# A change to a kernel

A Trainium2 kernel in raw Bass. Each change is traced through the code before it is run; then its result is given, and at the end why.

## The inputs

The reference program's inputs, by name, type and shape:

~~~text
L0_attn_hidden_states: float32 [2, 1024, 256]
L0_attn_Wqkv_w: float32 [4096, 256]
L0_attn_Wqkv_b: float32 [4096]
L0_attn_lambda_q1: float32 [128]
L0_attn_lambda_k1: float32 [128]
L0_attn_lambda_q2: float32 [128]
L0_attn_lambda_k2: float32 [128]
L0_attn_subln_w: float32 [256]
L0_attn_out_w: float32 [256, 2048]
L0_attn_out_b: float32 [256]
L0_ffn_W1: float32 [1024, 256]
L0_ffn_W2: float32 [256, 1024]
L0_ffn_W3: float32 [1024, 256]
L1_attn_Wq: float32 [256, 256]
L1_attn_bq: float32 [256]
L1_attn_Wk: float32 [256, 256]
L1_attn_bk: float32 [256]
L1_attn_Wv: float32 [256, 256]
L1_attn_bv: float32 [256]
L1_attn_Wo: float32 [256, 256]
L1_attn_bo: float32 [256]
L1_ffn_w12: float32 [8, 256, 256]
L1_ffn_w3: float32 [8, 256, 128]
L1_ffn_router_w: float32 [8, 256]
L1_ffn_expert_bias: float32 [8]
L1_ffn_sw1: float32 [1024, 256]
L1_ffn_sw2: float32 [1024, 256]
L1_ffn_sw3: float32 [256, 1024]
~~~

## The kernel

This version passes the check below. Parts that the changes do not touch are left out, as marked.

~~~python
from contextlib import ExitStack
import numpy as np
import concourse.bass as bass
from concourse import mybir
F32 = mybir.dt.float32
F32R = mybir.dt.float32r
BF16 = mybir.dt.bfloat16
ACT = mybir.ActivationFunctionType
ALU = mybir.AluOpType
AX = mybir.AxisListType
P = 128
B, T, HID = 2, 1024, 256
NT = T // P
KC = HID // P
HALF = 512
# ... lines 16 to 23 left out
UNITS0 = 12
SPLIT_STEPS = (8, 9, 10, 11)
# ... lines 26 to 34 stand in the diff
CH_F0, CH_SHARED, CH_ROUTED = 8, 8, 8
EXPERTS = 8
# ... lines 37 to 42 left out
def program(nc, d, ctx):
    def sem(name):
        return ctx.enter_context(nc.semaphore(name))
    def sb(name, shape, dt=F32, scope=ctx):
        return scope.enter_context(nc.sbuf_tensor(name, shape, dt))
    ps = [ctx.enter_context(nc.psum_tensor(f"ps{i}", [P, 2 * HALF], F32)) for i in range(4)]
    ring = [ps[0][:, 0:HALF], ps[0][:, HALF:], ps[1][:, 0:HALF], ps[1][:, HALF:]]
    xt_bank = [ps[2][:, 0:HALF], ps[2][:, HALF:], ps[3][:, 0:HALF], ps[3][:, HALF:]]
    X = sb("X", [P, NT, HID])
# ... lines 52 to 59 stand in the diff
    bb = sb("bb", [P, 4])
    rsel = sb("rsel", [P, 32])
    rbias = sb("rbias", [P, EXPERTS])
    first = sb("first", [P, EXPERTS])
# ... lines 64 to 73 left out
    with ExitStack() as s:
        mask_raw = sb("mask_raw", [P, P], F32, s)
# ... lines 76 to 85 left out
    with ExitStack() as s:
# ... lines 87 to 96 left out
        with ExitStack() as r:
            ramp = sb("ramp", [HEADS1, T], F32, r)
            ramp_hl = sb("ramp_hl", [HEADS1, 2, T], F32R, r)
            ones = sb("ones", [HEADS1, T], F32, r)
            zeros = sb("zeros", [2, T], F32, r)
        E1 = [sb(f"E1_{i}", [P, T], F32, s) for i in range(2)]
        E2 = [sb(f"E2_{i}", [P, T], F32, s) for i in range(2)]
        PT_h = [sb(f"PT_h{i}", [P, T], F32R, s) for i in range(2)]
        PT_l = [sb(f"PT_l{i}", [P, T], F32R, s) for i in range(2)]
# ... lines 106 to 113 left out
        On = [sb(f"On{i}", [P, 2, E0], F32, s) for i in range(2)]
        OT_h = [sb(f"OT_h{i}", [P, 4, P], F32R, s) for i in range(2)]
# ... lines 116 to 121 stand in the diff
    Wv_l = sb("Wv_l", [P, 2, KC, HID], F32R, s)
    Rw_raw = sb("Rw_raw", [P, KC, P], F32, s)
    Rw_h = sb("Rw_h", [P, KC, P], F32R, s)
    Rw_l = sb("Rw_l", [P, KC, P], F32R, s)
    Fw_raw = [sb(f"Fw_raw{i}", [P, FFN_COLS], F32, s) for i in range(2)]
    Wb_raw = sb("Wb_raw", [P, KC, 4 * P], F32, s)
# ... lines 128 to 137 stand in the diff
        LG = Hf[0]
        sc = sb("sc", [P, NT, EXPERTS], F32, s)
        sel = sb("sel", [P, NT, EXPERTS], F32, s)
        ta = sb("ta", [P, NT, EXPERTS], F32, s)
        tb = sb("tb", [P, NT, EXPERTS], F32, s)
        comb_oh = sb("comb_oh", [P, 2, NT, EXPERTS], F32, s)
        comb, oh = comb_oh[:, 0], comb_oh[:, 1]
        tm = sb("tm", [P, NT], F32, s)
# ... lines 146 to 160 stand in the diff
    w2_in = sem("w2_in")
    x_in = sem("x_in")
# ... lines 163 to 173 left out
    pre_dve = sem("pre_dve")
# ... lines 175 to 243 left out
    filled = sem("filled")
# ... lines 245 to 251 left out
    rows_ready = sem("rows_ready")
    rows_out = sem("rows_out")
# ... lines 254 to 260 stand in the diff
    nm_both = sem("nm_both")
    nm_hi = sem("nm_hi")
    nm_lo = sem("nm_lo")
    nt_ps = sem("nt_ps")
    n_done = sem("n_done")
    t_ready = sem("t_ready")
    t_used = sem("t_used")
    pv1_done = sem("pv1_done")
    ots_done = [sem("ots_done0"), sem("ots_done1")]
# ... lines 270 to 280 left out
    def tile(i, n=P):
# ... lines 282 to 288 stand in the diff
        return ps[2 if alone and t % 2 else 3][:, HALF:]
    def root_cols(a, half):
        return a.rearrange("p (h t) -> p h t", h=2)[:, :, tile(half, NT // 2)]
    def v_bank(t):
        return ps[3 - t % 2][:, HALF:HALF + E0]
# ... lines 294 to 300 left out
    def out0(s, late):
# ... lines 302 to 304 left out
        if not NT <= s < NT + NT // 2:
# ... lines 306 to 325 stand in the diff
                body(q, False)
        else:
            body(0, False)
        body(n - 1, True)
# ... lines 330 to 336 stand in the diff
        return kb, max(half, kb * P), half + HALF
    LN_B = 4 * NT
    UNITS_IT = UNITS0 + NT
# ... lines 340 to 345 stand in the diff
        def load_wa(g):
            sp.dma_start(Wa_raw[:], d["wa"][g]).then_inc(wa_in, 16)
        def load_ba(g):
            sp.dma_start(ba[:], d["ba"][g]).then_inc(ba_in, 16)
# ... lines 350 to 369 stand in the diff
            sp.dma_start(Fw_raw[j % 2][:, 0:2 * KC * P], d["fa"][c]).then_inc(fw_in[j % 2], 16)
# ... lines 371 to 373 left out
        sp.dma_start(w2a[:], d["w2"]).then_inc(w2_in, 16)
# ... lines 375 to 377 left out
        for t, src in ((ident, "ident"), (mask_raw, "mask"), (bb, "bb"), (rsel, "rsel"), (subln, "subln")):
            sp.dma_start(t[:], d[src]).then_inc(const_in, 16)
        for t, src in ((rows_bc, "rows"), (lam_in, "lam"), (rbias, "rbias"), (first, "first")):
            sp.dma_start(t[:], d[src].partition_broadcast(P)).then_inc(const_in, 16)
# ... lines 382 to 386 left out
        for r in range(2):
            sp.dma_start(d["krows"][:, r], ones[:]).then_inc(rows_out, 16)
        sp.dma_start(d["krows"][:, 2:4], ramp_hl[:].bitcast(F32)).then_inc(rows_out, 16)
        sp.dma_start(d["qrows"][0:2], zeros[:]).then_inc(rows_out, 16)
        sp.dma_start(d["qrows"][2:4], ones[0:2]).then_inc(rows_out, 16)
        sp.wait_ge(w2_out, 16)
        sp.wait_ge(rows_out, 80)
        with sp.Fori(0, B) as b:
# ... lines 395 to 407 left out
            sp.dma_start(Wv_raw[:], d["wvo"]).then_inc(wv_in, 16)
            sp.dma_start(Rw_raw[:], d["rw"]).then_inc(rw_in, 16)
            sp.dma_start(Wb_raw[:], d["wb"]).then_inc(wb_in, 16)
# ... lines 411 to 416 left out
            for c in range(2, CH_SHARED):
                if c == QUAD:
# ... lines 419 to 421 left out
                    for e in range(EXPERTS):
                        src = d["combs"].rearrange("(t e) p -> e t p", e=EXPERTS)[e]
                        sp.dma_start(comb_bc[:, e], src.partition_broadcast(P)).then_inc(comb_in, 16)
# ... lines 425 to 429 left out
            for q in range(STORES):
                sp.wait_ge(ln_done, LN_B * b + LN_B - NT + (q + 1) * (NT // STORES))
                t = slice(q * (NT // STORES), (q + 1) * (NT // STORES))
                sp.dma_start(d["out"][b].rearrange("(t p) n -> p t n", p=P)[:, t], X[:, t]).then_inc(out_done, 16)
        sp.wait_ge(out_done, 16 * STORES * B + 1)
    @block.tensor
    def _(pe):
# ... lines 437 to 485 left out
        def attn0_group(b, g, out, last):
# ... lines 487 to 495 left out
            def scores(n):
# ... lines 497 to 501 left out
                for m in range(2):
                    if n >= 1:
                        pe.wait_ge(exp_done[m], STEPS0 * it + n)
# ... lines 505 to 511 stand in the diff
                i = n % NT
                if n < NT:
                    pe.wait_ge(v_lo, NT * it + n + 1)
                pe.wait_ge(pt_lo, STEPS0 * it + n + 1)
                if n >= 1:
                    pe.wait_ge(o_done, STEPS0 * it + n)
                for kb in range(i + 1):
                    mm = pass3(pe, ps[3][:, 0:E0], PT_h[n % 2][:, tile(kb)], PT_l[n % 2][:, tile(kb)], V_h[:, kb, :], V_l[:, kb, :],
                               kb == 0, kb == i)
                mm.then_inc(pv_done, 1)
            def transpose_p(n):
# ... lines 523 to 527 left out
                for kb in range(n % NT + 1):
# ... lines 529 to 620 left out
                mm = pass3(pe, ring[n % 2], Wb_h[:, c, w], Wb_l[:, c, w], XT_h[:, c, x], XT_l[:, c, x], c == 0, c == KC - 1)
            mm.then_inc(u_mm, 1)
# ... lines 623 to 638 stand in the diff
            for i in range(4):
                mm = nc.tensor.transpose(ps[3][:, tile(i)], nmax1_cols[:, 4 * h + i, :].bitcast(F32), ident[:])
# ... lines 641 to 667 stand in the diff
                for half in range(2):
                    pe.wait_ge(ots_done[half], H + 2)
                for t in range(NT):
                    mm = nc.tensor.matmul(ps[3][:, HALF + tile(t, 32).start:HALF + tile(t, 32).stop], OTs[:, tile(t)], rsel[:],
                                          start=True, stop=True)
                mm.then_inc(o_ps, 1)
            for kind, n in slot1(h):
                if kind == "a":
                    score_piece(b, h + 1, n)
                elif kind == "t":
                    score_piece_t(n)
                elif kind == "n":
# ... lines 680 to 690 stand in the diff
                for c in range(KC):
                    for r in range(2):
                        mm = nc.tensor.transpose(xt_bank[j][:, c * 2 * P + r * P:c * 2 * P + (r + 1) * P],
                                                 O1[:, 2 * j + r, tile(c)], ident[:])
# ... lines 695 to 716 left out
        def router_weights(b):
            pe.wait_ge(rt_dve, R_B * b + R_B)
            nc.tensor.transpose(ps[0][:, 0:P], comb_oh[:].rearrange("p a t e -> p (a t e)"), ident[:]).then_inc(ct_ps, 1)
        for h in range(2):
            transpose_x(0, 0, h)
        pe.wait_ge(pre_dve, 8)
# ... lines 723 to 727 left out
        with pe.Fori(0, B) as b:
# ... lines 729 to 732 left out
            pe.wait_ge(pre_dve, 13)
# ... lines 734 to 741 left out
            for kind, n in FIRST1:
# ... lines 743 to 747 left out
                elif kind == "V":
                    values1(b, n)
                elif kind == "a":
                    if n == PIECES1 - 1:
                        pe.wait_ge(o_zero, b + 1)
                        pe.wait_ge(v1_done, NT * b + NT)
# ... lines 754 to 760 stand in the diff
            ffn(b, 1, CH_F0, CH_SHARED + CH_ROUTED)
            for h in range(2):
                transpose_x(b + 1, 0, h)
    @block.scalar
    def _(act):
        def x_parts(b, k, h):
            for j in (2 * h, 2 * h + 1):
                act.wait_ge(xt_ps, LN_B // 2 * b + 4 * k + j + 1)
                nc.scalar.copy(XT_h[:, :, tile(j, 2 * P)], xt_bank[j].rearrange("p (c n) -> p c n", c=KC)).then_inc(xt_hi, 1)
# ... lines 770 to 772 left out
        def split_wa(it, i):
            if i == 0:
                act.wait_ge(wa_in, 16 * it + 16)
                q = slice(2 * D0, UNITS0 // 2 * D0)
# ... lines 777 to 779 left out
            nc.scalar.copy(Wa_h[part], Wa_raw[part]).then_inc(wa_hi, 1)
# ... lines 781 to 784 left out
        def take0(it, u):
            if u < UNITS0:
                act.wait_ge(pj_mm, UNITS_IT * it + u + 1)
                dst = K_h[:, u // 2, tile(u % 2, HALF)] if u < 4 else \
                    Q_h[:, (u - 4) // 4, (u - 4) // 2 % 2, tile(u % 2, HALF)]
                nc.scalar.activation(dst, ring[u % 4], ACT.Identity, bias=ba[:, u // 2:u // 2 + 1]).then_inc(pj_hi, 1)
        def out_root(it, half):
            act.wait_ge(or_var, 2 * it + half + 1)
            nc.scalar.activation(root_cols(orms[:, 1], half), root_cols(orms[:, 0], half), ACT.Sqrt).then_inc(or_act, 1)
        def out_high(it, t, alone=False):
# ... lines 795 to 797 left out
            nc.scalar.copy(OT_h[t % 2][:], out_bank(t, alone).rearrange("p (c n) -> p c n", c=4)).then_inc(ot_hi, 1)
        def attn0_group(b, g, out, last):
# ... lines 800 to 804 left out
            def high(n):
# ... lines 806 to 809 left out
                nc.scalar.copy(PT_h[n % 2][:, 0:w], ps[2][:, 0:w]).then_inc(pt_hi, 1)
            def squares(n):
                act.wait_ge(o_done, STEPS0 * it + n + 1)
                act.wait_ge(sq_done, STEPS0 * it + n + 1)
                nc.scalar.activation(sq_junk[:].unsqueeze(1), O[:, n % NT, bass.ds(g % 2 * 2 + n // NT, 1), :], ACT.Square,
                                     accum_out=ssq[:, bass.ds(g % 2 * STEPS0 + n, 1)]).then_inc(sq_done, 1)
            for s in range(STEPS0):
# ... lines 817 to 821 left out
                for m, e in ((0, E1[s % 2]), (1, E2[s % 2])):
# ... lines 823 to 825 left out
                    nc.scalar.activation(e[:, 0:w], ps[m][:, 0:w], ACT.Exp, bias=nmax[:, s % 4, m:m + 1],
                                         accum_out=lsum[:, s % 4, m:m + 1]).then_inc(exp_done[m], 1)
                for t in v_tiles(s):
                    act.wait_ge(pj_dve, UNITS_IT * it + UNITS0 + t + 1)
                    nc.scalar.copy(V_h[:, t, :], O[:, t, bass.ds(g % 2 * 2 + 1, 1), :]).then_inc(v_hi, 1)
# ... lines 831 to 837 left out
            for kind, n in tail0(last):
# ... lines 839 to 848 left out
                elif kind == "v":
                    if n == STEPS0 - 2:
# ... lines 851 to 853 left out
                        nc.scalar.copy(Wo_h[:], Wo_raw[:]).then_inc(wo_hi, 1)
# ... lines 855 to 865 left out
        def ffn_split(b, c, j):
            cc = b * CHUNKS + c
            act.wait_ge(fw_in[j % 2], b * (CHUNKS * 16) + (c + (2 - j % 2)) * 16)
            nc.scalar.copy(Fw_h[j][:], Fw_raw[j % 2][:]).then_inc(fw_hi, 1)
        def ffn(b, c0, chunks, routed_from):
            def body(q, last, routed=False):
                for j in range(QUAD):
# ... lines 873 to 877 left out
                    for h in range(2):
                        act.wait_ge(gate_mm, 2 * cc + h + 1)
                        act.wait_ge(gu_used, 2 * cc + h + 1)
                        nc.scalar.activation(silu_g[h][:], ps[2 + h][:, 0:HALF], ACT.Silu).then_inc(silu_done, 1)
                        if routed:
                            act.wait_ge(hm_done, 2 * (b * EXPERTS + (c - (CH_F0 + CH_SHARED))) + h + 1)
                        else:
                            act.wait_ge(gu_used, 2 * cc + h + 3)
                        nc.scalar.copy(H_h[j % 2][:, tile(h, HALF)], Hf[j % 2][:, tile(h, HALF)]).then_inc(h_hi, 1)
            if routed_from is None:
                quads(act, chunks // QUAD, body)
            else:
                with act.Fori(0, (routed_from - c0) // QUAD) as q:
                    body(q, False)
                for q in range((routed_from - c0) // QUAD, chunks // QUAD):
                    body(q, q == chunks // QUAD - 1, True)
        def split_wb(it):
            act.wait_ge(wb_in, 16 * it + 16)
            nc.scalar.copy(Wb_h[:], Wb_raw[:]).then_inc(wb_hi, 1)
        def project1(b, n):
            r, h = unit1(n)
            act.wait_ge(u_mm, 8 * b + n + 1)
            nc.scalar.activation(QK_h[:, r, tile(h, HALF)], ring[n % 2], ACT.Identity, bias=bb[:, r:r + 1]).then_inc(u_hi, 1)
        def max_rows(b, h, half):
            rows = slice(h % 2 * SLOT1 + MAX_ROW, h % 2 * SLOT1 + MAX_ROW + 2)
            act.wait_ge(nt_ps, 2 * (HEADS1 * b + h) + half + 1)
            nc.scalar.copy(QS[rows, h // 2 % PAIRS1, tile(half, HALF)], ps[3][rows, 0:HALF]).then_inc(n_done, 1)
        def attn1_head(b, h):
            H = HEADS1 * b + h
# ... lines 907 to 916 stand in the diff
                elif kind == "c" and n == 0:
                    act.wait_ge(pv1_done, 3 * H + 1 + 3)
                    nc.scalar.copy(OTs[:, 0:HALF], ps[2][:, 0:HALF]).then_inc(ots_done[0], 1)
        def attn1_out(b):
            for j in range(NT // 2):
                act.wait_ge(o1t_ps, 4 * b + j + 1)
                nc.scalar.copy(O1T_h[:, :, tile(j, 2 * P)],
                               xt_bank[j].rearrange("p (c n) -> p c n", c=KC)).then_inc(o1t_hi, 1)
        def router(b):
            act.wait_ge(lg_t, b + 1)
            nc.scalar.activation(ta[:], ps[1][:].rearrange("p (t n) -> p t n", t=NT)[:, :, 0:EXPERTS], ACT.Exp,
                                 scale=-1.0).then_inc(sig_exp, 1)
# ... lines 929 to 937 left out
        act.wait_ge(pre_dve, 13)
        nc.scalar.activation(lam_exp[:], lam_sum[:], ACT.Exp).then_inc(pre_act, 1)
        with act.Fori(0, B) as b:
# ... lines 941 to 952 left out
            nc.scalar.copy(Wv_h[:], Wv_raw[:]).then_inc(wv_hi, 1)
# ... lines 954 to 957 left out
            for kind, n in FIRST1:
                if kind == "U":
# ... lines 960 to 966 stand in the diff
            attn1_out(b)
# ... lines 968 to 978 left out
    def _(dve):
# ... lines 980 to 985 left out
        def residual(b, k, t, y):
            nc.vector.tensor_tensor(X[:, t, :], y, X[:, t, :], ALU.add).then_inc(z_done, 1)
        def stats(b, k, t):
            dve.wait_ge(z_done, LN_B * b + NT * k + t + 1)
            nc.vector.bn_stats(st[:, t, :], X[:, t, :]).then_inc(ln_st, 1)
# ... lines 991 to 1018 left out
        def take0(it, u):
            h, l = (K_h, K_l) if u < 4 else (Q_h, Q_l)
            at = (slice(None), u // 2) if u < 4 else (slice(None), (u - 4) // 4, (u - 4) // 2 % 2)
# ... lines 1022 to 1026 left out
        def out_mean(it, g, half):
            dve.wait_ge(sq_done, STEPS0 * it + (STEPS0 if half else STEPS0 - NT // 2) + 1)
            nc.vector.tensor_scalar(root_cols(orms[:, 0], half), root_cols(ssq[:, bass.ds(g % 2 * STEPS0, STEPS0)], half),
                                    1.0 / E0, EPS, ALU.mult, ALU.add).then_inc(or_var, 1)
        def out_rstd(it, half):
            dve.wait_ge(or_act, 2 * it + half + 1)
            nc.vector.reciprocal(root_cols(orstd[:], half), root_cols(orms[:, 1], half)).then_inc(or_done, 1)
            dve.wait_ge(or_done, 2 * it + half + 1)
# ... lines 1035 to 1045 left out
        def attn0_group(b, g, out, last):
            it = b * GROUPS0 + g
            def project_out(s, late):
                for kind, t in out0(s, late) if out else ():
# ... lines 1050 to 1053 left out
                    else:
                        dve.wait_ge(y_mm, NT * (it - 1) + t + 1)
                        nc.vector.tensor_tensor(X[:, t, :], ring[t % 2 * 2 + 1][:, 0:HID], X[:, t, :],
                                                ALU.add).then_inc(y_added, 1)
# ... lines 1058 to 1069 left out
            def output(n):
                dve.wait_ge(pv_done, STEPS0 * it + n + 1)
                nc.vector.tensor_scalar(O[:, n % NT, bass.ds(g % 2 * 2 + n // NT, 1), :],
                                        ps[3][:, 0:E0].unsqueeze(1), rsum[:, n % 8, 0:1], None,
                                        ALU.mult).then_inc(o_done, 1)
            for s in range(STEPS0):
# ... lines 1076 to 1086 left out
                for m in range(2):
                    dve.wait_ge(s_ready[m], STEPS0 * it + s + 1)
                    nc.vector.tensor_reduce(nmax[:, s % 4, m:m + 1], ps[m][:, 0:(s % NT + 1) * P], AX.X, ALU.max,
                                            negate=True).then_inc(nmax_ready[m], 1)
                for t in v_tiles(s):
                    dve.wait_ge(pj_mm, UNITS_IT * it + UNITS0 + t + 1)
                    nc.vector.tensor_tensor(O[:, t, bass.ds(g % 2 * 2 + 1, 1), :], v_bank(t).unsqueeze(1),
                                            bva[:].unsqueeze(1), ALU.add).then_inc(pj_dve, 1)
# ... lines 1095 to 1123 left out
        def ffn(b, layer, c0, chunks, routed):
            if not routed:
# ... lines 1126 to 1128 left out
                nc.vector.memset(ps[1][:], 0.0).then_inc(y_zero, 1)
                if layer == 1:
                    dve.wait_ge(ct_ps, b + 1)
                    nc.vector.tensor_copy(combT[:], ps[0][0:NT * EXPERTS, 0:P]).then_inc(ct_copy, 1)
                    dve.wait_ge(ct_copy, b + 1)
                    nc.vector.memset(ps[0][:, 0:HALF], 0.0).then_inc(y_zero, 1)
            with dve.Fori(0, chunks // QUAD) as q:
                for j in range(QUAD):
                    c = q * QUAD + (c0 + j)
                    cc = b * CHUNKS + c
                    for h in range(2):
# ... lines 1140 to 1145 left out
                        if routed:
                            dve.wait_ge(gu_used, 2 * cc + h + 3)
                            dve.wait_ge(comb_in, EXPERTS * 16 * b + EXPERTS * 16)
                            nc.vector.tensor_tensor(Hf[j % 2][:, n], Hf[j % 2][:, n],
                                                    comb_bc[:, bass.ds(q * QUAD + j, 1), tile(h, 4)]
                                                    .rearrange("p e t n -> p (e t n)"), ALU.mult).then_inc(hm_done, 1)
        def ffn_out(b, k, c_end):
            def bank(t):
# ... lines 1154 to 1157 left out
            add_norm(b, k, bank, lambda t: ring[t // 2][:, tile(t % 2, HID)])
        def project1(b, n):
            r, h = unit1(n)
            dve.wait_ge(u_hi, 8 * b + n + 1)
            nc.vector.scalar_tensor_tensor(out=QK_l[:, r, tile(h, HALF)], in0=ring[n % 2], scalar=bb[:, r:r + 1],
                                           in1=QK_h[:, r, tile(h, HALF)].bitcast(F32), op0=ALU.add,
                                           op1=ALU.subtract).then_inc(u_lo, 1)
        def row_max(H, k):
# ... lines 1166 to 1173 stand in the diff
            tiles = tile(h, 4)
            dve.wait_ge(a_used, PIECES1 * H + k + 3)
            if h == 1:
                nc.vector.tensor_tensor(nmax1[:, tiles], nmax1_part[:, 0], nmax1_part[:, 1], ALU.min).then_inc(nm_both, 1)
                dve.wait_ge(nm_both, H + 1)
            full = nmax1[:, tiles].unsqueeze(2).to_broadcast([P, 4, 2])
            high, low = (nmax1_cols[:, tiles, MAX_ROW + i::SLOT1] for i in range(2))
            nc.vector.tensor_copy(high, full).then_inc(nm_hi, 1)
            dve.wait_ge(nm_hi, 2 * H + h + 1)
            nc.vector.tensor_tensor(low, full, high.bitcast(F32), ALU.subtract).then_inc(nm_lo, 1)
        def attn1_head(b, h):
            H = HEADS1 * b + h
            def output(h):
                H = HEADS1 * b + h
                summed = ps[3][:, HALF:HALF + NT * 32].rearrange("p (t e) -> p t e", t=NT)
                dve.wait_ge(o_ps, H + 1)
                nc.vector.reciprocal(rsum1[:], summed[:, :, D1]).then_inc(rs1_done, 1)
                dve.wait_ge(rs1_done, H + 1)
                nc.vector.tensor_tensor(O1[:, :, tile(h, D1)], summed[:, :, 0:D1],
                                        rsum1[:].unsqueeze(2).to_broadcast([P, NT, D1]), ALU.mult).then_inc(o1_done, 1)
            for kind, n in slot1(h):
# ... lines 1195 to 1206 stand in the diff
                n = tile(j, 2 * P)
                nc.vector.tensor_tensor(O1T_l[:, :, n], xt_bank[j].rearrange("p (c n) -> p c n", c=KC),
# ... lines 1209 to 1212 left out
        def router(b):
            for h in range(2):
                dve.wait_ge(lg_mm, 2 * b + h + 1)
                nc.vector.tensor_copy(LG[:, tile(h, HALF)], ps[0][:, tile(h, HALF)]).then_inc(lg_copy, 1)
            dve.wait_ge(sig_exp, b + 1)
            done = [0]
            def then(ins):
                done[0] += 1
                ins.then_inc(rt_dve, 1)
                dve.wait_ge(rt_dve, R_B * b + done[0])
# ... lines 1223 to 1245 left out
            assert done[0] == R_B
        dve.wait_ge(w2_in, 32)
        src, dst = w2a, w2b
        for n, h in enumerate((1, 2, 4)):
            v, o = (a[:].rearrange("p (g r h) n -> p g r (h n)", r=2, h=h) for a in (src, dst))
            nc.vector.tensor_tensor(o[:, :, 0], v[:, :, 0], v[:, :, 1], ALU.add).then_inc(pre_dve, 1)
            nc.vector.tensor_tensor(o[:, :, 1], v[:, :, 0], v[:, :, 1], ALU.subtract).then_inc(pre_dve, 1)
            dve.wait_ge(pre_dve, 2 + 2 * n)
            src, dst = dst, src
# ... lines 1255 to 1257 left out
        nc.vector.tensor_copy(hada[:], hada_raw[:]).then_inc(pre_dve, 1)
        nc.vector.tensor_copy(w2_h[:], src[:]).then_inc(pre_hi, 1)
        dve.wait_ge(pre_hi, 1)
# ... lines 1261 to 1268 stand in the diff
                                           accum_out=lam_sum[:, k:k + 1]).then_inc(pre_dve, 1)
        nc.vector.tensor_scalar(subln[:], subln[:], 1.0 - LAMBDA_INIT, None, ALU.mult)
        dve.wait_ge(pre_act, 1)
        nc.vector.scalar_tensor_tensor(out=neglam[:], in0=lam_exp[:, 1:2], scalar=-LAMBDA_INIT, in1=lam_exp[:, 0:1],
                                       op0=ALU.add, op1=ALU.subtract).then_inc(pre_dve, 1)
        dve.wait_ge(pre_dve, 14)
# ... lines 1275 to 1280 left out
        with dve.Fori(0, B) as b:
# ... lines 1282 to 1288 left out
            attn0_group(b, GROUPS0 - 1, True, True)
            attn0_out(b)
# ... lines 1291 to 1297 stand in the diff
                        x_parts(b, 2, 1)
                    project1(b, n)
                elif kind == "V":
                    dve.wait_ge(v1_mm, NT * b + n + 1)
                    nc.vector.tensor_tensor(Vs[:, n, :, 0:D1], ring[2 + n % 2][:, 0:HID].rearrange("p (h e) -> p h e", h=HEADS1),
                                            rows_bc[:, 2, :].rearrange("p (h e) -> p h e", h=HEADS1),
                                            ALU.add).then_inc(v1_done, 1)
                    if n == 0:
# ... lines 1306 to 1312 stand in the diff
            router(b)
# ... lines 1314 to 1319 left out
    def _(pool):
        def low(dst, full, high):
            return nc.gpsimd.tensor_tensor(dst, full, high.bitcast(F32), ALU.subtract)
        def split_wa(it, i):
            pool.wait_ge(wa_hi, 4 * it + i + 1)
            part = (slice(None), i // 2, tile(i % 2, PROJ0 // 2))
            low(Wa_l[part], Wa_raw[part], Wa_h[part]).then_inc(wa_lo, 1)
        def attn0_group(b, g, last):
            it = b * GROUPS0 + g
            for n in range(STEPS0):
# ... lines 1330 to 1336 left out
                nc.gpsimd.tensor_tensor(e1, e1, e2, ALU.add).then_inc(p_ready, 1)
# ... lines 1338 to 1372 left out
        def add_bias(src, row):
            nc.gpsimd.tensor_tensor(X[:], src[:], rows_bc[:, row, :].unsqueeze(1).to_broadcast([P, NT, HID]),
                                    ALU.add).then_inc(xb_done, 1)
        def ffn(b, c0, chunks):
            def body(q, last):
                for j in range(QUAD):
                    c = q * QUAD + (c0 + j)
                    if not (last and j == QUAD - 1):
                        ffn_split(b, c + 1, (j + 1) % QUAD)
                    for h in range(2):
                        n = tile(h, HALF)
                        pool.wait_ge(h_hi, 2 * (b * CHUNKS + c) + h + 1)
# ... lines 1385 to 1391 stand in the diff
            low(Wb_l[:], Wb_raw[:], Wb_h[:]).then_inc(wb_lo, 1)
# ... lines 1393 to 1396 left out
        for free in (a_used, t_used):
            pool.sem_inc(free, 2)
        pool.sem_inc(pv1_done, 3)
        for free in (*ots_done, o1_done):
# ... lines 1401 to 1406 left out
        with pool.Fori(0, B) as b:
# ... lines 1408 to 1412 left out
                attn0_group(b, g, False)
# ... lines 1414 to 1419 stand in the diff
            pool.wait_ge(xt_ps, LN_B // 2 * b + 12)
            add_bias(X, 1)
# ... lines 1422 to 1426 left out
def kernel(**inputs):
# ... lines 1428 to 1431 left out
    def rows(w):
        return w.T.reshape(-1, P, w.shape[0]).transpose(1, 0, 2)
# ... lines 1434 to 1481 left out
    d["krows"] = nc.dram_tensor("krows", (HEADS1, 4, T), F32, kind="Internal").ap()
    d["qrows"] = nc.dram_tensor("qrows", (4, T), F32, kind="Internal").ap()
    d["combs"] = nc.dram_tensor("combs", (NT * EXPERTS, P), F32, kind="Internal").ap()
# ... lines 1485 to 1487 left out
~~~

## The check

Each version is built for the chip and then run in the instruction-level simulator with its race detector on. The run must end, and the outputs must be finite and agree with the reference within bounds. A version can fail by a data race, a semaphore race, a deadlock, NaN or inf, wrong values, a read of memory that it has not written, or a refusal by the build. The simulator fills memory that was never written with NaN and refuses most reads of bytes that still belong to an earlier tile.

## Change 1, to the kernel above

~~~diff
--- before.py
+++ after.py
@@ -26,9 +26,10 @@
 STEPS0 = 2 * NT
 HEADS1, D1 = 16, 16
 SLOT1 = 64
-ROWS1 = 52
+LOW_K1 = 48
 PAIRS1 = 4
-STACK_LOADS = 8
+BUFS1 = 4
+STACK_LOADS = 4
 PIECES1 = 12
 MAX_ROW = 32
 SCALE1 = float(D1 ** -0.5)
@@ -52,8 +53,8 @@
     XT_h = sb("XT_h", [P, KC, T], F32R)
     XT_l = sb("XT_l", [P, KC, T], F32R)
     ident = sb("ident", [P, P])
-    ident_bf = sb("ident_bf", [P, P], BF16)
-    mask_bf = sb("mask_bf", [P, P], BF16)
+    ident_r = sb("ident_r", [P, P], F32R)
+    mask_r = sb("mask_r", [P, P], F32R)
     rows_bc = sb("rows_bc", [P, 3, HID])
     subln = sb("subln", [P, KC])
     eps_col = sb("eps_col", [P, 1])
@@ -116,6 +117,7 @@
         OT_l = [sb(f"OT_l{i}", [P, 4, P], F32R, s) for i in range(2)]
     s = ctx
     Vs = sb("Vs", [P, NT, HEADS1, 32], F32, s)
+    causal = sb("causal", [P, HALF], BF16, s)
     nmax1_cols = sb("nmax1_cols", [P, NT, P], F32R, s)
     Wv_raw = sb("Wv_raw", [P, 2, KC, HID], F32, s)
     Wv_h = sb("Wv_h", [P, 2, KC, HID], F32R, s)
@@ -128,10 +130,10 @@
     Wb_h = sb("Wb_h", [P, KC, 4 * P], F32R, s)
     Wb_l = sb("Wb_l", [P, KC, 4 * P], F32R, s)
     with ExitStack() as s:
+        comb_bc = sb("comb_bc", [P, EXPERTS, NT, P], F32, s)
         Fw_h = [sb(f"Fw_h{i}", [P, FFN_COLS], F32R, s) for i in range(QUAD)]
         Fw_l = [sb(f"Fw_l{i}", [P, FFN_COLS], F32R, s) for i in range(QUAD)]
         silu_g = [sb(f"silu_g{i}", [P, HALF], F32, s) for i in range(2)]
-        comb_bc = sb("comb_bc", [P, EXPERTS, NT, P], F32, s)
         Hf = [sb(f"Hf{i}", [P, T], F32, s) for i in range(2)]
         H_h = [sb(f"H_h{i}", [P, T], F32R, s) for i in range(2)]
         H_l = [sb(f"H_l{i}", [P, T], F32R, s) for i in range(2)]
@@ -146,15 +148,16 @@
         combT = sb("combT", [NT * EXPERTS, P], F32, s)
         Xn = sb("Xn", [P, NT, HID], F32, s)
     with ExitStack() as s:
+        QS = sb("QS", [P, BUFS1, T], F32R, s)
+        KS = sb("KS", [P, PAIRS1, T], F32R, s)
         QK_h = sb("QK_h", [P, 4, T], F32R, s)
         QK_l = sb("QK_l", [P, 4, T], F32R, s)
-        QS = sb("QS", [P, PAIRS1, T], F32R, s)
-        KS = sb("KS", [P, PAIRS1, T], F32R, s)
         PT = sb("PT", [P, PIECES1, HALF], F32, s)
         nmax1 = sb("nmax1", [P, NT], F32, s)
         nmax1_part = sb("nmax1_part", [P, 2, NT // 2], F32, s)
         rsum1 = sb("rsum1", [P, NT], F32, s)
-        OTs = sb("OTs", [P, T], F32, s)
+        OTs = Wv_raw[:].rearrange("p a c n -> p (a c n)")
+        masked = Wb_raw
         O1 = sb("O1", [P, NT, HID], F32, s)
         O1T_h, O1T_l = QS[:, 0:KC], QS[:, KC:2 * KC]
     const_in = sem("const_in")
@@ -254,7 +257,8 @@
     u_mm = sem("u_mm")
     u_hi = sem("u_hi")
     u_lo = sem("u_lo")
-    stack_in = [sem(f"stack_in{i}") for i in range(2 * PAIRS1)]
+    ks_in = [sem(f"ks_in{i}") for i in range(PAIRS1)]
+    qs_in = [sem(f"qs_in{i}") for i in range(BUFS1)]
     o_zero = sem("o_zero")
     a_ready = sem("a_ready")
     a_used = sem("a_used")
@@ -282,7 +286,7 @@
         return slice(i * n, (i + 1) * n)
     def key_span(i):
         w = (i + 1) * P
-        return [(a, min(max(w, a + 2 * P), a + HALF)) for a in range(0, w, HALF)]
+        return [(a, min(w, a + HALF)) for a in range(0, w, HALF)]
     def v_tiles(s):
         return (2 * s, 2 * s + 1) if s < 2 else (s + 2,) if s + 2 < NT else ()
     def out_bank(t, alone):
@@ -306,20 +310,20 @@
             return []
         return [("t", i) for i in (t + late,) if i < NT] + [("y", t - 1 + late)]
     def slot1(h):
-        order = """t0 t1 a0 a1 o0 t2 a2 a3 n1 t3 a4 a5 t4 t5 v0 t6 a6 a7 t7 n0 t8 a8 a9 t9 v1 t10 a10 t11 a11
-                   v2 c0 c1""".split()
+        order = """t0 a0 t1 a1 n1 w2 a2 t2 a3 t3 a4 a5 c1 t4 a6 t5 v0 a7 o0 t6 n0 a8 t7 c0 t8 a9 t9 v1 a10 t10 a11
+                   t11""".split()
         tokens = [(x.rstrip("0123456789"), int(x.lstrip("abcdefghijklmnopqrstuvwxyz"))) for x in order]
         if h == 0:
-            tokens.remove(("o", 0))
+            tokens = [t for t in tokens if t[0] not in ("w", "o") and t != ("c", 1)]
         if h == HEADS1 - 1:
-            tokens = [t for t in tokens if t[0] != "a" and t != ("n", 0)] + [("end", 0)]
+            tokens = [t for t in tokens if t[0] != "a" and t != ("n", 0)]
+        if h == HEADS1:
+            tokens = [("w", 2), ("c", 1), ("o", 0)]
         return tokens
     FIRST1 = [(x.rstrip("0123456789"), int(x.lstrip("abcdefghijklmnopqrstuvwxyzVU"))) for x in
               """U0 U1 V0 V1 U2 U3 V2 V3 U4 U5 V4 V5 U6 U7 V6 V7 a0 a1 a2 a3 a4 a5 a6 a7 a8 a9 n0 a10 a11""".split()]
     def unit1(n):
         return 2 * (n // 4) + n % 2, n // 2 % 2
-    def slot_rows(h, n=ROWS1):
-        return slice(h % 2 * SLOT1, h % 2 * SLOT1 + n)
     def quads(eng, n, body):
         if n > 2:
             with eng.Fori(0, n - 1) as q:
@@ -330,7 +334,7 @@
     def a_piece(k):
         i, a = (k, 0) if k < 4 else (4 + (k - 4) // 2, (k - 4) % 2 * HALF)
         z = min((i + 1) * P, a + HALF)
-        return i, a, z, max(z, a + 2 * P)
+        return i, a, z, z
     def t_piece(k):
         kb = k % 4 + (4 if k >= 8 else 0)
         half = 0 if k < 4 else HALF
@@ -340,6 +344,7 @@
     R_B = 20
     STORES = 4
     CONSTS = 9
+    FILLS = 8
     block = ctx.enter_context(nc.Block())
     @block.sync
     def _(sp):
@@ -350,20 +355,28 @@
             sp.dma_start(bva[:], d["bva"][g].partition_broadcast(P)).then_inc(ba_in, 16)
         def load_stack(b, p):
             half, slot = p // PAIRS1, p % PAIRS1
+            q, k = 2 * half, 2 * half + 1
+            if p == 0:
+                sp.wait_ge(filled, FILLS * b + FILLS)
+                sp.nop(nofuse=True)
             if slot == 0:
                 sp.wait_ge(u_lo, 8 * b + 4 * half + 4)
+            if p >= PAIRS1:
+                sp.wait_ge(t_ready, PIECES1 * (HEADS1 * b + 2 * (p - PAIRS1) + 2))
+            ks = KS[:, slot].bitcast(F32)
             for h in (2 * p, 2 * p + 1):
                 at, heads = h % 2 * SLOT1, slice(h % 8 * D1, h % 8 * D1 + D1)
-                if half:
-                    sp.wait_ge(t_ready, PIECES1 * (HEADS1 * b + h - 2 * PAIRS1 + 1))
-                done = stack_in[h % (2 * PAIRS1)]
-                q, k = 2 * half, 2 * half + 1
-                for dst, row, src in ((QS, at, QK_h[heads, q]), (KS, at, QK_h[heads, k]), (QS, at + D1, QK_l[heads, q]),
-                                      (KS, at + D1, QK_h[heads, k]), (QS, at + ROWS1 - D1, QK_h[heads, q]),
-                                      (KS, at + ROWS1 - D1, QK_l[heads, k])):
-                    sp.dma_start(dst[row:row + D1, slot].bitcast(F32), src.bitcast(F32)).then_inc(done, 16)
-                for dst, src in ((QS, d["qrows"]), (KS, d["krows"][h])):
-                    sp.dma_start(dst[at + MAX_ROW:at + MAX_ROW + 4, slot].bitcast(F32), src).then_inc(done, 16)
+                for row, src in ((at, QK_h), (at + D1, QK_h), (at + LOW_K1, QK_l)):
+                    sp.dma_start(ks[row:row + D1], src[heads, k].bitcast(F32)).then_inc(ks_in[slot], 16)
+                sp.dma_start(ks[at + MAX_ROW:at + MAX_ROW + 4], d["krows"][h]).then_inc(ks_in[slot], 16)
+            for h in (2 * p, 2 * p + 1):
+                at, heads = h % 2 * SLOT1, slice(h % 8 * D1, h % 8 * D1 + D1)
+                if h >= BUFS1:
+                    sp.wait_ge(t_ready, PIECES1 * (HEADS1 * b + h - BUFS1 + 1))
+                qs, done = QS[:, h % BUFS1].bitcast(F32), qs_in[h % BUFS1]
+                for row, src in ((at, QK_h), (at + D1, QK_l), (at + LOW_K1, QK_h)):
+                    sp.dma_start(qs[row:row + D1], src[heads, q].bitcast(F32)).then_inc(done, 16)
+                sp.dma_start(qs[at + MAX_ROW:at + MAX_ROW + 4], d["qrows"]).then_inc(done, 16)
         def load_chunk(b, c, j, down):
             cc = b * CHUNKS + c
             sp.wait_ge(fw_lo, cc + 1)
@@ -505,7 +518,7 @@
                     for a, z in key_span(i):
                         mm = pass3(pe, ps[m][:, a:z], Q_h[:, h, m, tile(i)], Q_l[:, h, m, tile(i)],
                                    K_h[:, m, a:z], K_l[:, m, a:z], True, True)
-                    mm = nc.tensor.matmul(ps[m][:, tile(i)], ident_bf[:], mask_bf[:],
+                    mm = nc.tensor.matmul(ps[m][:, tile(i)], ident_r[:], mask_r[:],
                                           start=False, stop=True, skip_group_check=True)
                     mm.then_inc(s_ready[m], 1)
             def weigh_values(n):
@@ -623,16 +636,15 @@
         def score_piece(b, h, k):
             H = HEADS1 * b + h
             if k == 0:
-                pe.wait_ge(stack_in[h % (2 * PAIRS1)], 16 * STACK_LOADS * (2 * b + h // (2 * PAIRS1) + 1))
+                pe.wait_ge(ks_in[h // 2 % PAIRS1], 32 * STACK_LOADS * (2 * b + h // (2 * PAIRS1) + 1))
+                pe.wait_ge(qs_in[h % BUFS1], 16 * STACK_LOADS * (HEADS1 // BUFS1 * b + h // BUFS1 + 1))
             if h == 0 and k < 2:
                 pe.wait_ge(u_lo, 8 * b + 7 + k)
             pe.wait_ge(a_used, PIECES1 * H + k + 1)
             i, a, z, scored = a_piece(k)
-            bank, slot, at = ps[0][:, tile(k % 2, HALF)], h // 2 % PAIRS1, slot_rows(h)
-            mm = nc.tensor.matmul(bank[:, 0:scored - a], QS[at, slot, tile(i)], KS[at, slot, a:scored], start=True, stop=True)
-            if z == (i + 1) * P:
-                mm = nc.tensor.matmul(bank[:, z - P - a:z - a], ident_bf[:], mask_bf[:], start=False, stop=True,
-                                      skip_group_check=True)
+            bank = ps[0][:, tile(k % 2, HALF)]
+            mm = nc.tensor.matmul(bank[:, 0:z - a], QS[:, h % BUFS1, tile(i)], KS[:, h // 2 % PAIRS1, a:z], start=True,
+                                  stop=True)
             mm.then_inc(a_ready, 1)
         def max_rows(H, h):
             pe.wait_ge(nm_lo, 2 * H + h + 1)
@@ -641,27 +653,28 @@
             mm.then_inc(nt_ps, 1)
         def attn1_head(b, h):
             H = HEADS1 * b + h
-            def score_piece_t(k):
-                if k in (0, 4):
-                    pe.wait_ge(n_done, 2 * H + (2 if k else 1))
-                pe.wait_ge(t_used, PIECES1 * H + k + 1)
-                kb, a, z = t_piece(k)
-                bank, base = ps[1][:, tile(k % 2, HALF)], z - HALF
-                n, slot, at = min(a, z - 2 * P), h // 2 % PAIRS1, slot_rows(h)
-                mm = nc.tensor.matmul(bank[:, n - base:], KS[at, slot, tile(kb)], QS[at, slot, n:z], start=True, stop=True)
+            def score_piece_t(n):
+                if n in (0, 4):
+                    pe.wait_ge(n_done, 2 * H + (2 if n else 1))
+                pe.wait_ge(t_used, PIECES1 * H + n + 1)
+                kb, a, z = t_piece(n)
+                bank, base = ps[1][:, tile(n % 2, HALF)], z - HALF
+                mm = nc.tensor.matmul(bank[:, a - base:], KS[:, h // 2 % PAIRS1, tile(kb)], QS[:, h % BUFS1, a:z],
+                                      start=True, stop=True)
                 if a == kb * P:
-                    mm = nc.tensor.matmul(bank[:, a - base:a - base + P], mask_bf[:], ident_bf[:], start=False, stop=True,
+                    mm = nc.tensor.matmul(bank[:, a - base:a - base + P], mask_r[:], ident_r[:], start=False, stop=True,
                                           skip_group_check=True)
                 mm.then_inc(t_ready, 1)
-            def weigh_values(rd):
-                pe.wait_ge(t_used, PIECES1 * H + 4 * rd + 4 + 2)
-                if rd < 2:
-                    pe.wait_ge(ots_done[rd], H + 1)
+            def weigh_values(h, wave):
+                H = HEADS1 * b + h
+                pe.wait_ge(t_used, PIECES1 * H + 4 * wave + 4 + 2)
+                if wave < 2:
+                    pe.wait_ge(ots_done[wave], H + 1)
                 for c in range(4):
-                    kb, a, z = t_piece(4 * rd + c)
+                    kb, a, z = t_piece(4 * wave + c)
                     mm = nc.tensor.matmul(ps[2][32 * c:32 * c + 32, a:z], Vs[:, kb, h, :],
-                                          PT[:, 4 * rd + c, a - (z - HALF):], start=rd < 2, stop=True,
-                                          skip_group_check=rd == 2, tile_position=(0, 32 * c))
+                                          PT[:, 4 * wave + c, a - (z - HALF):], start=wave < 2, stop=True,
+                                          skip_group_check=wave == 2, tile_position=(0, 32 * c))
                 mm.then_inc(pv1_done, 1)
             def output(H):
                 pe.wait_ge(o1_done, H + 1)
@@ -680,11 +693,11 @@
                     pe.wait_ge(n_done, 2 * H + 2 - n)
                     max_rows(H + 1 - n, n)
                 elif kind == "v":
-                    weigh_values(n)
+                    weigh_values(h, n)
+                elif kind == "w":
+                    weigh_values(h - 1, n)
                 elif kind == "o":
                     output(H - 1)
-                elif kind == "end":
-                    output(H)
         def attn1_out(b):
             pe.wait_ge(o1_done, HEADS1 * b + HEADS1 + 1)
             for j in range(NT // 2):
@@ -754,7 +767,7 @@
                     score_piece(b, 0, n)
                 elif kind == "n":
                     max_rows(b * HEADS1, n)
-            for h in range(HEADS1):
+            for h in range(HEADS1 + 1):
                 attn1_head(b, h)
             attn1_out(b)
             router(b)
@@ -907,10 +920,11 @@
             for kind, n in slot1(h):
                 if kind == "t":
                     kb, a, z = t_piece(n)
+                    at = a - (z - HALF)
                     if n % 4 == 0:
                         act.wait_ge(pv1_done, 3 * H + n // 4 + 1)
                     act.wait_ge(t_ready, PIECES1 * H + n + 1)
-                    nc.scalar.activation(PT[:, n, a - (z - HALF):], ps[1][:, n % 2 * HALF + a - (z - HALF):(n % 2 + 1) * HALF],
+                    nc.scalar.activation(PT[:, n, at:], ps[1][:, n % 2 * HALF + at:(n % 2 + 1) * HALF],
                                          ACT.Exp, scale=SCALE1).then_inc(t_used, 1)
                 elif kind == "n":
                     max_rows(b, h + 1 - n, n)
@@ -960,7 +974,7 @@
                     project1(b, n)
                 elif kind == "n":
                     max_rows(b, 0, n)
-            for h in range(HEADS1):
+            for h in range(HEADS1 + 1):
                 attn1_head(b, h)
             act.wait_ge(rw_in, 16 * b + 16)
             nc.scalar.copy(Rw_h[:], Rw_raw[:]).then_inc(rw_hi, 1)
@@ -1166,8 +1180,14 @@
             i, a, z, _ = a_piece(k)
             dst = nmax1[:, i:i + 1] if i < 4 else nmax1_part[:, k % 2, i - 4:i - 3]
             dve.wait_ge(a_ready, PIECES1 * H + k + 1)
-            nc.vector.tensor_reduce(dst, ps[0][:, k % 2 * HALF:k % 2 * HALF + z - a], AX.X, ALU.max,
-                                    negate=True).then_inc(a_used, 1)
+            if z == (i + 1) * P:
+                dve.nop(nofuse=True)
+                nc.vector.tensor_tensor_reduce(out=masked[:, k % 2, 0:z - a], in0=ps[0][:, k % 2 * HALF:k % 2 * HALF + z - a],
+                                               in1=causal[:, HALF - (z - a):], scale=-1.0, scalar=3e38, op0=ALU.add,
+                                               op1=ALU.min, accum_out=dst).then_inc(a_used, 1)
+            else:
+                nc.vector.tensor_reduce(dst, ps[0][:, k % 2 * HALF:(k % 2 + 1) * HALF], AX.X, ALU.max,
+                                        negate=True).then_inc(a_used, 1)
             if k not in (3, PIECES1 - 1):
                 return
             h = 0 if k == 3 else 1
@@ -1195,12 +1215,10 @@
                 if kind == "a":
                     row_max(H + 1, n)
                 elif kind == "c" and n == 1:
-                    dve.wait_ge(pv1_done, 3 * H + 3 + 3)
+                    dve.wait_ge(pv1_done, 3 * H + 3)
                     nc.vector.tensor_copy(OTs[:, HALF:], ps[2][:, HALF:]).then_inc(ots_done[1], 1)
                 elif kind == "o":
                     output(h - 1)
-                elif kind == "end":
-                    output(h)
         def attn1_out(b):
             for j in range(NT // 2):
                 dve.wait_ge(o1t_hi, 4 * b + j + 1)
@@ -1261,8 +1279,8 @@
         nc.vector.tensor_tensor(w2_l[:], src[:], w2_h[:].bitcast(F32), ALU.subtract).then_inc(pre_dve, 1)
         dve.wait_ge(const_in, CONSTS * 16)
         nc.vector.memset(eps_col[:], EPS).then_inc(pre_dve, 1)
-        nc.vector.tensor_copy(ident_bf[:], ident[:]).then_inc(pre_dve, 1)
-        nc.vector.tensor_copy(mask_bf[:], mask_raw[:]).then_inc(pre_dve, 1)
+        nc.vector.tensor_copy(ident_r[:], ident[:]).then_inc(pre_dve, 1)
+        nc.vector.tensor_copy(mask_r[:], mask_raw[:]).then_inc(pre_dve, 1)
         for k in range(2):
             nc.vector.tensor_tensor_reduce(out=lam_prod[:, k, :], in0=lam_in[:, 2 * k, :], in1=lam_in[:, 2 * k + 1, :],
                                            scale=1.0, scalar=0.0, op0=ALU.mult, op1=ALU.add,
@@ -1291,7 +1309,7 @@
             x_parts(b, 1, 1)
             ffn(b, 0, 0, CH_F0, False)
             ffn_out(b, 1, CH_F0)
-            dve.wait_ge(filled, 2 * b + 2)
+            dve.wait_ge(filled, FILLS * b + FILLS)
             for kind, n in FIRST1:
                 if kind == "U":
                     if n == 2:
@@ -1306,7 +1324,7 @@
                         nc.vector.memset(ps[2][:, 0:HALF], 0.0).then_inc(o_zero, 1)
                 elif kind == "a":
                     row_max(b * HEADS1, n)
-            for h in range(HEADS1):
+            for h in range(HEADS1 + 1):
                 attn1_head(b, h)
             attn1_out(b)
             x_parts(b, 3, 1)
@@ -1385,7 +1403,8 @@
                         low(H_l[j % 2][:, n], Hf[j % 2][:, n], H_h[j % 2][:, n]).then_inc(h_lo, 1)
                     if c0 == 0 and c < len(fills):
                         nc.gpsimd.memset(*fills[c]).then_inc(filled, 1)
-            fills = [(nmax1_cols[:].bitcast(F32), 0.0), (Vs[:], 1.0)]
+            fills = [(nmax1_cols[:].bitcast(F32), 0.0), (Vs[:], 1.0)] + \
+                [(a[:, tile(i, 2)].bitcast(F32), 0.0) for a in (QS, KS) for i in range(2)]
             quads(pool, chunks // QUAD, body)
         def split_wb(it):
             pool.wait_ge(wb_hi, it + 1)
@@ -1414,6 +1433,11 @@
             attn0_group(b, GROUPS0 - 1, True)
             attn0_out(b)
             ffn(b, 0, CH_F0)
+            nc.gpsimd.memset(causal[:], 0.0).then_inc(filled, 1)
+            pool.wait_ge(filled, FILLS * b + FILLS - 1)
+            pool.nop(nofuse=True)
+            nc.gpsimd.affine_select(out=causal[:, HALF - P:], in_=causal[:, HALF - P:], pattern=[[-1, P]],
+                                    compare_op=ALU.is_ge, fill=-1e30, base=0, channel_multiplier=1).then_inc(filled, 1)
             pool.wait_ge(wv_hi, b + 1)
             low(Wv_l[:], Wv_raw[:], Wv_h[:]).then_inc(wv_lo, 1)
             split_wb(b)
~~~

### Trace

1. The hunks, in order.
 - Constants: `ROWS1` goes, `LOW_K1 = 48`, `BUFS1 = 4`, `STACK_LOADS = 4`.
 - `ident_bf`/`mask_bf` become F32R `ident_r`/`mask_r`.
 - New `causal` [P, 512] BF16. `comb_bc` becomes first in the FFN scope; `QS` (now [P, BUFS1, T]) and `KS` become first in the attention scope.
 - `OTs` becomes a view of `Wv_raw`, `masked` a view of `Wb_raw`.
 - `stack_in` splits into `ks_in` and `qs_in`.
 - `key_span` and `a_piece` drop the 256-column minimum.
 - `slot1` is reordered and gains an extra slot, h = 16.
 - `FILLS = 8`; `load_stack` is rewritten.
 - PE: mask operands, `score_piece`, `score_piece_t`, `weigh_values`, token dispatch, head loop.
 - ACT: `at` in the exp, head loop.
 - DVE: `row_max` with `tensor_tensor_reduce`, the `c1` wait, the `filled` wait, head loop.
 - Pool: longer `fills`, the `causal` memset and `affine_select`.

2. Aliasing of the moved buffers. `comb_bc` is 8*8*128*4 = 32 KiB per partition; `QS` and `KS` are 16 KiB each, 32 KiB together, so both scopes shift their followers equally. Do the new fills of `QS`/`KS` in the layer-0 FFN hit live `comb_bc`? Pool waits `h_hi`, ACT's routed copy waits `hm_done`, and `comb_bc` is loaded from `combs`, which only the router of the same b produces. Closed. The 1 KiB shift of the ctx buffers against attention-0 buffers depends on left-out loads.

3. Fills. Six memsets, one `causal` memset and one `affine_select` make 8 = `FILLS`. Pool waits 8b+7 before the select; SP and DVE wait 8b+8. The select keeps p - col >= 0, so the last 128 columns are the causal triangle. `causal[:, HALF - (z - a):]` aligns that triangle with the piece's end; for k = 3, z - a = 512, the whole tensor. The engines are legal: GpSimd touches only SBUF, and DVE has one PSUM input, as the Trainium skill requires.

4. The `masked` and `OTs` views. `Wb_raw` is [P, 2, 512], which fits `masked[:, k % 2, 0:z - a]`. Piece k+2 is preceded by PE's wait `a_used >= 12H+k+3` (2 preloaded), so piece k is complete. `Wv_raw` has 2*2*256 = 1024 columns, so `OTs` fits. Could `c0` of head h overwrite `OTs[:, 0:HALF]` before `o0` reads head h-1? PE order is v0, a7, o0, t6; ACT reaches `c0` after waiting for t6 and t7, and the Trainium skill's TensorE page states that matmuls complete in program order. Closed. `c1` waits 3H+3, that is 3(H-1)+3+3: wave 2 of head h-1. Slot 16 supplies w2, c1, o0 for head 15.

5. Semaphore counts of the stacks. `ks_in`: 2 heads * 4 DMAs * 16 = 128 = 32*4 per load, two loads per b; the wait is 128*(2b + h//8 + 1). `qs_in`: 4*16 = 64 per head, four loads per b; the wait is 64*(4b + h//4 + 1). Reloads wait `t_ready` of the previous user, which follows the earlier PE waits. Counts agree.

6. Rows of the stacks. Q rows at 0 Q_h, 16 Q_l, 32..35 `qrows`, 48 Q_h; K rows K_h, K_h, `krows`, K_l; gap 36..47 is zero from the fills. Matmuls now contract all 128 partitions: `QS[:, h % BUFS1, ...]` with `KS[:, h // 2 % PAIRS1, ...]`. The other 64 rows of a Q buffer must stay zero, because K there holds the partner head. Buffer h%4 always has the same parity, so the DMAs keep it so.

7. Who writes rows 32 and 33 (the negated maximum)? ACT `max_rows` is untouched by the diff: `nc.scalar.copy(QS[rows, h // 2 % PAIRS1, tile(half, HALF)], ps[3][rows, 0:HALF])`. The second index is still h // 2 % 4, while the DMAs and matmuls now use h % 4. Values:
 - h=0: writes buffer 0, reads 0, right.
 - h=1: writes buffer 0 rows 96:98, reads buffer 1.
 - h=2: writes buffer 1 rows 32:34, reads 2.
 - h=3: writes buffer 1 rows 96:98, reads 3.
 - h=4: writes buffer 2, reads 0.
 - h=15: writes buffer 3, reads 3.
 
 So head 1's exponent gets no maximum subtracted, and foreign rows become non-zero.

8. Is this only a value fault, or also unordered? Head 3's first copy is `n0` of slot 2: ACT writes `QS[96:98, 1, 0:512]` after `nt_ps`. Head 5 belongs to buffer 1, at = 64; SP runs `sp.wait_ge(t_ready, 12*(16b + 2))`, which is the end of slot 1, then DMAs `d["qrows"]` into `qs[96:100]` of buffer 1. Nothing in ACT waits on `qs_in[1]`; the only wait for that load is PE's `qs_in` for head 5 at a0 of slot 4. SP waits for nothing that ACT's copy for head 3 produces. Both write partitions 96 and 97, columns 0..511, with no order between them. The same occurs for head 4: ACT writes `QS[32:34, 2]` in slot 3, while head 6's `qrows` DMA is free from the end of slot 2.

9. Could PE reads conflict earlier? Head 1's first-half copy into buffer 0 in slot 0 comes after PE's t0..t3; t7..t11 read columns 512 and up, so columns 0..511 are not being read. Head 1's second-half copy follows head 0's t11 through the `n1` transpose. Those are ordered, so slot 2 is the first collision.

10. Remaining places: `mask_r`/`ident_r` are written in the preamble before the count that PE's `pre_dve` wait for 13 needs. The `t4` wait `n_done >= 2H+2` is met by `n1`, ahead of it in both queues. No deadlock appears.

11. Weighing: the stale index in `max_rows` gives wrong softmax shifts on every schedule, and also an ACT write unordered with the `qrows` DMA into the same bytes. The race detector should report during slot 2 of b = 0, before outputs are compared. The forecast is a data race, with wrong values as what would remain if the detector missed it.

Verdict before the run: it fails with a data race (chance of passing: 3 in 100).

### Result

The version produced NaN or inf.

~~~text
NonfiniteError: rsum1 has 13248 nonfinite elements, 80.859375%
~~~

## Trying a fix

Step 7 found it: ACT's `max_rows` still indexes `QS` by `h // 2 % PAIRS1`. Wrong exponent shifts can underflow a row sum to zero, giving the 13248 nonfinite elements (80.859375%) of `rsum1`. The repair must name the buffer that PE reads, `h % BUFS1`.

~~~diff
--- before.py
+++ after.py
@@ -915,5 +915,5 @@
             rows = slice(h % 2 * SLOT1 + MAX_ROW, h % 2 * SLOT1 + MAX_ROW + 2)
             act.wait_ge(nt_ps, 2 * (HEADS1 * b + h) + half + 1)
-            nc.scalar.copy(QS[rows, h // 2 % PAIRS1, tile(half, HALF)], ps[3][rows, 0:HALF]).then_inc(n_done, 1)
+            nc.scalar.copy(QS[rows, h % BUFS1, tile(half, HALF)], ps[3][rows, 0:HALF]).then_inc(n_done, 1)
         def attn1_head(b, h):
             H = HEADS1 * b + h
~~~

Each head's negated maximum now lands in its own half of the buffer that PE reads, so the partner half stays zero. Within one b, the next `qrows` load of that buffer waits for all twelve `t_ready` counts of the head, which follow both `n_done` waits, so the write is ordered too. No count or space total changes. The remaining risk is a second fault in the reordered slots or in left-out lines; a pass is likely. Chance of passing: 88 in 100.

The patched version passed the check.

The pass confirms that the stale index was the whole fault that this check meets; the patched version was not run on a chip. The patch cures it: each shift reaches the buffer that PE reads, with no added wait and no part of the change given up. The pass does not show whether step 8's race would have been reported. No other printed line writes `QS` by the old index.

## Why change 1 failed

The softmax shift must sit in the buffer and rows that PE reads, a rule that comes from the code. Before the change, loads, matmuls and the ACT copy all used the pair index, and `slot_rows` kept the matmuls off the partner's 64 rows. With all 128 partitions contracted, a foreign shift also meets the partner's `krows` ones. The misplaced shift is arithmetic, so a chip would be harmed too.

The trace in hindsight. Step 7 found the exact line, but step 11 went wrong: "The race detector should report during slot 2 of b = 0", with values second. The effect of a missing or foreign shift was never followed through `ACT.Exp`, the `rsel` matmul and `nc.vector.reciprocal`. An overflowed exp gives inf, which becomes NaN where it meets a zero of `rsel`, whose values are not printed; an underflowed row sum of 0 gives inf. The second could reach `rsum1`.

Step 7's list also skipped heads 7 and 8, whose index agrees but whose buffers still carry a foreign shift.

Step 8's unordered pair, head 3's ACT copy against head 5's `qrows` DMA in buffer 1, still follows from the printed waits, but the result does not report it; whether the detector would, had the run gone on, is not shown. The patched version lacks it: head 3 writes buffer 3, and head 5's copy into buffer 1 comes after PE's `qs_in` wait and `row_max`.

To carry over. When a buffer's index changes from pair to head, check every writer of that buffer, including undiffed ones. Then carry a missing softmax shift through the exp, the selector matmul and the reciprocal before calling the damage finite.
